# A change to a kernel

A Trainium2 kernel in raw Bass. Each change is traced through the code before it is run; then its result is given, and at the end why.

## The inputs

From the reference program:

~~~python
kernel_name = 'mk_gnn_preln_d1_gnn_r64_0878eb'
_drawn_inputs = setup_inputs
def setup_inputs(seed: int=0):
    np.random.seed(seed)
    _w = jnp.asarray
    def _rec_inputs():
        import jax
        import jax.numpy as jnp
        _gk = jax.random.key(seed)
        x = -0.000202 + 1 * jax.random.normal(jax.random.fold_in(_gk, 1), (100000, 64), jnp.float32)
        src = jax.random.randint(jax.random.fold_in(_gk, 2), (25000,), 0, 100000, jnp.int32)
        dst = jax.random.randint(jax.random.fold_in(_gk, 3), (25000,), 0, 100000, jnp.int32)
        _o = jnp.argsort(dst, stable=True)
        src = src[_o]
        dst = dst[_o]
        edge_attr_32 = 0.000189758 + 1.00013 * jax.random.normal(jax.random.fold_in(_gk, 11), (25000, 32), jnp.float32)
        return (x, src, dst, edge_attr_32)
    x, src, dst, edge_attr_32 = _rec_inputs()
    def _L0_gnn_setup():
        import jax, jax.numpy as jnp
        import numpy as np
        N_NODES = 100000
        N_EDGES = 25000
        NODE_F = 64
        EDGE_F = 32
        BN_EPS = 1e-05
        key = jax.random.key(seed)
        ks = jax.random.split(key, 8)
        in_dim = 2 * NODE_F + EDGE_F
        scale = 1.0 / np.sqrt(in_dim)
        return {'node_attrs': jax.random.normal(ks[0], (N_NODES, NODE_F), jnp.float32), 'edge_index': jax.random.randint(ks[1], (2, N_EDGES), 0, N_NODES, jnp.int64), 'edge_attrs': jax.random.normal(ks[2], (N_EDGES, EDGE_F), jnp.float32), 'W_f': jax.random.normal(ks[3], (in_dim, NODE_F), jnp.float32) * scale, 'b_f': jnp.zeros((NODE_F,), jnp.float32), 'W_s': jax.random.normal(ks[4], (in_dim, NODE_F), jnp.float32) * scale, 'b_s': jnp.zeros((NODE_F,), jnp.float32), 'gamma': jnp.ones((NODE_F,), jnp.float32), 'beta': jnp.zeros((NODE_F,), jnp.float32)}
    _L0_gnn_all = _L0_gnn_setup()
    _L0_gnn_in = {k: v for k, v in _L0_gnn_all.items() if k in ('W_f', 'b_f', 'W_s', 'b_s', 'gamma', 'beta')}
    del _L0_gnn_all
    return {'x': x, 'src': src, 'dst': dst, 'edge_attr_32': edge_attr_32, 'L0_gnn_W_f': _L0_gnn_in['W_f'], 'L0_gnn_b_f': _L0_gnn_in['b_f'], 'L0_gnn_W_s': _L0_gnn_in['W_s'], 'L0_gnn_b_s': _L0_gnn_in['b_s'], 'L0_gnn_gamma': _L0_gnn_in['gamma'], 'L0_gnn_beta': _L0_gnn_in['beta']}
def setup_inputs(seed=0):
    import zlib
    import numpy as np
    out = dict(_drawn_inputs(seed))
    spreads = {'L0_gnn_b_f': (0.0, 0.8),
     'L0_gnn_b_s': (0.0, 0.8),
     'L0_gnn_gamma': (1.0, 0.2),
     'L0_gnn_beta': (0.0, 0.1)}
    factors = {}
    for name, (base, spread) in spreads.items():
        noise = np.random.default_rng([zlib.crc32(name.encode()), seed]).standard_normal(out[name].shape)
        drawn = base * np.exp(spread * noise) if base else spread * noise
        out[name] = jnp.asarray(drawn.astype(out[name].dtype))
    for name, factor in factors.items():
        out[name] = (out[name] * factor).astype(out[name].dtype)
    return out
~~~

## The kernel

This version passes the check below. Parts that the changes do not touch are left out, as marked.

~~~python
from contextlib import ExitStack
import concourse.bass as bass
from concourse import mybir
F32 = mybir.dt.float32
BF16 = mybir.dt.bfloat16
I32 = mybir.dt.int32
ALU = mybir.AluOpType
ACT = mybir.ActivationFunctionType
AX = mybir.AxisListType
P = 128
NODES, EDGES, F, EF = 100000, 25000, 64, 32
EPS = 1e-5
TILES = 4
GATHERED = 2 * TILES
BULK = 16
ROWS = GATHERED + BULK
E_COLS = EDGES // P
E_REST = EDGES - P * E_COLS
ALL_TILES = E_COLS + 1
GROUPS = ALL_TILES // TILES
# ... lines 21 to 23 left out
LAST_ROWS = N_ROWS - BULK * LAST
UNROLL = 6
ITERS = LAST // UNROLL
SKEW = 4
# ... lines 28 to 41 stand in the diff
K_BLK = 32
BLOCKS = [(r, min(S_BLK, SPILL * BULK - r)) for r in range(0, SPILL * BULK, S_BLK)]
SPILLED_BLOCKS = len(BLOCKS)
BLOCKS += [(r, min(K_BLK, N_ROWS - r)) for r in range(SPILL * BULK, N_ROWS, K_BLK)]
# ... lines 46 to 57 left out
SPLIT = 3
class Group:
    def __init__(self, it, off):
        self.it, self.off = it, off
    def back(self, n):
        return Group(self.it, self.off - n)
    @property
    def known(self):
        return isinstance(self.it, int)
    @property
    def n(self):
        return self.it * UNROLL + self.off
    def slot(self, ring):
        return self.off % ring
    def uses(self, ring):
        return self.it * (UNROLL // ring) + self.off // ring
    def exists(self):
        return not self.known or 0 <= self.n < GROUPS
    def nodes(self):
        return not self.known or SKEW <= self.n < STEPS
    @property
    def first_row(self):
        return 0 if self.exists() else GATHERED
    @property
    def end_row(self):
        return ROWS if self.nodes() else GATHERED
def wait_group(eng, sem, g, per=1):
    if not g.known or g.n >= 0:
        eng.wait_ge(sem, per * (g.n + 1) if per > 1 else g.n + 1)
def in_steps(g):
    return not g.known or 0 <= g.n < STEPS
def run_groups(eng, step, extra):
    for u in range(UNROLL):
        step(Group(0, u))
    with eng.Fori(1, ITERS) as it:
        for u in range(UNROLL):
            step(Group(it, u))
    for u in range(GROUPS - LAST + extra):
        step(Group(ITERS, u))
def build(nc, x, src, dst, ea, w_f, b_f, w_s, b_s, gamma, beta, out, msgs, y_spill):
    x_rows = x[0:P * N_ROWS, :].rearrange("(p r) f -> p r f", p=P)
# ... lines 99 to 104 stand in the diff
        def keep(name, shape, dt=F32):
            return outer.enter_context(nc.sbuf_tensor(name, shape, dt))
        y_kept = keep("y_kept", [P, KEPT_ROWS, F])
        ones = keep("ones", [P, P])
        ident = keep("ident", [P, P])
# ... lines 110 to 120 stand in the diff
            return ctx.enter_context(nc.sbuf_tensor(name, shape, dt))
        def ps(name, shape):
            return ctx.enter_context(nc.psum_tensor(name, shape, F32))
        ids = sb("ids", [P, 2, ALL_TILES], I32)
        src_f = sb("src_f", [P, ALL_TILES])
# ... lines 126 to 133 stand in the diff
        b_part = sb("b_part", [SPLIT, SPLIT, 2 * F], BF16)
# ... lines 135 to 148 stand in the diff
        row_lnv = sb("row_lnv", [P, ROWS])
        z_t = sb("z_t", [P, TILES, P])
        ea_t = sb("ea_t", [P, P])
# ... lines 152 to 160 stand in the diff
        gap = sb("gap", [P, TILES])
        moved = sb("moved", [P, TILES])
        target = sb("target", [P, UNROLL, TILES], I32)
# ... lines 164 to 175 stand in the diff
        w_loaded = sem("w_loaded")
        w_cleared = sem("w_cleared")
        masks_set = sem("masks_set")
        masks_made = sem("masks_made")
        consts = sem("consts")
        prep = sem("prep")
# ... lines 182 to 189 stand in the diff
        centred = sem("centred")
        squared = sem("squared")
        ssq_done = sem("ssq_done")
# ... lines 193 to 198 stand in the diff
        ea_copied = sem("ea_copied")
        z_turned = sem("z_turned")
        z_copied = sem("z_copied")
        v_done = sem("v_done")
        spl_steps = sem("spl_steps")
        spl_done = sem("spl_done")
# ... lines 205 to 211 stand in the diff
        later_done = sem("later_done")
        comb_done = sem("comb_done")
# ... lines 214 to 221 left out
        X_LAST, EA_LAST = 2, 3
        block = ctx.enter_context(nc.Block(no_gpsimd_drain=True))
        @block.sync
        def _(sp):
            for c, v in enumerate((src, dst)):
                sp.dma_start(ids[:, c, 0:E_COLS],
                             v[0:P * E_COLS].rearrange("(p t) -> p t", p=P)).then_inc(ids_main, 16)
            for c, v in enumerate((src, dst)):
                sp.dma_start(ids[0:E_REST, c, E_COLS:ALL_TILES],
                             v[P * E_COLS:EDGES].rearrange("(p t) -> p t", t=1)).then_inc(ids_rest, 16)
                sp.dma_start(ids[E_REST:P, c, E_COLS:ALL_TILES],
                             v[0:P - E_REST].rearrange("(p t) -> p t", t=1)).then_inc(ids_rest, 16)
            sp.wait_ge(w_cleared, 1)
            for c, (w, b) in enumerate(((w_f, b_f), (w_s, b_s))):
                cols = slice(c * F, (c + 1) * F)
                sp.dma_start(w_z[0:F, cols], w[0:F, :]).then_inc(w_loaded, 16)
                sp.dma_start(w_z[F:2 * F, cols], w[F:2 * F, :]).then_inc(w_loaded, 16)
                for j in range(TILES):
                    sp.dma_start(w_e[j * EF:(j + 1) * EF, j, cols], w[2 * F:2 * F + EF, :]).then_inc(w_loaded, 16)
                sp.dma_start(b_row[:, cols], b.rearrange("(a f) -> a f", a=1).to_broadcast([SPLIT, F])
# ... lines 242 to 248 stand in the diff
                    sp.dma_start(xn[0:N_REST, slot, LAST_ROWS, :],
                                 x[P * N_ROWS:NODES, :]).then_inc(x_loaded[slot], 16)
                else:
# ... lines 252 to 259 stand in the diff
                    sp.dma_start(eas[0:E_REST, slot, TILES - 1, :],
                                 ea[P * E_COLS:EDGES, :]).then_inc(ea_loaded[slot], 16)
                    sp.dma_start(eas[E_REST:P, slot, TILES - 1, :],
                                 ea[0:P - E_REST, :]).then_inc(ea_loaded[slot], 16)
# ... lines 264 to 270 stand in the diff
                    load_edges(g)
            whole = N_ROWS // BULK * BULK
            def zero_table(u):
                n = whole // ZERO_PARTS
                sp.dma_start(m_rows[:, u * n:(u + 1) * n, :].rearrange("p (n r) f -> p n (r f)", r=BULK),
                              zeros[:, :].unsqueeze(1).to_broadcast([P, n // BULK, BULK * F])
                              ).then_inc(table_zeroed, 16)
                if u == ZERO_PARTS - 1:
                    sp.dma_start(m_rows[:, whole:N_ROWS, :],
                                  zeros[:, 0:(N_ROWS - whole) * F].rearrange("p (r f) -> p r f", f=F)
                                  ).then_inc(table_zeroed, 16)
                    over = (N_REST + DUMP) // 96
                    sp.dma_start(msgs[P * N_ROWS:NODES + DUMP, :].rearrange("(p r) f -> p (r f)", p=96),
                                  zeros[0:96, 0:over * F]).then_inc(table_zeroed, 16)
            for u in range(SLOTS):
                load(Group(0, u))
            sp.wait_ge(zeros_set, 1)
            done = ZERO_EARLY
            for u in range(SLOTS, UNROLL + 1):
                end = min(ZERO_PARTS, 2 * ZERO_EARLY + 1 + 3 * (u - SLOTS))
                for k in range(done, end):
                    zero_table(k)
                done = end
                if u < UNROLL:
                    load(Group(0, u))
            with sp.Fori(1, ITERS) as it:
                for u in range(UNROLL):
                    load(Group(it, u))
            for u in range(GROUPS - LAST + SKEW):
                load(Group(ITERS, u))
        @block.gpsimd
        def _(pool):
            pool.sem_inc(slots_free, UNROLL - 1)
            pool.memset(ident[:, :], 0.0).then_inc(masks_set, 1)
            pool.memset(upto[:, :], 1.0).then_inc(masks_set, 1)
            pool.wait_ge(masks_set, 2)
            pool.affine_select(out=ident[:, :], in_=ident[:, :], compare_op=ALU.not_equal, fill=1.0,
                               base=0, pattern=[[-1, P]], channel_multiplier=1).then_inc(masks_made, 1)
            pool.affine_select(out=upto[:, :], in_=upto[:, :], compare_op=ALU.is_ge, fill=0.0,
                               base=0, pattern=[[-1, P]], channel_multiplier=1).then_inc(masks_made, 1)
            def gather(n, tiles):
                if n >= G_SLOTS:
                    pool.wait_ge(centred, n - G_SLOTS + 1)
                for j in tiles:
                    for c in range(2):
                        pool.indirect_dma_start(
                            xg[:, n % G_SLOTS, 2 * j + c, :], None, x,
                            bass.IndirectOffsetOnAxis(ap=ids[:, c, n * TILES + j:n * TILES + j + 1], axis=0),
                        ).then_inc(gathered[n % G_SLOTS], 16)
            def accumulate(n):
# ... lines 321 to 324 left out
                pool.sem_inc(slots_free, 1)
                for j in range(TILES):
                    pool.indirect_dma_start(
                        msgs, bass.IndirectOffsetOnAxis(ap=target[:, n % UNROLL, j:j + 1], axis=0),
                        comb[:, n % UNROLL, j, :], None, compute_op=ALU.add,
# ... lines 330 to 347 left out
            pool.wait_ge(accumulated, 16 * ALL_TILES)
        @block.vector
        def _(dve):
            dve.memset(zeros[:, :], 0.0).then_inc(zeros_set, 1)
            dve.memset(w_e[:, :, :], 0.0).then_inc(w_cleared, 1)
            dve.wait_ge(ids_main, 32)
            dve.wait_ge(ids_rest, 64)
            dve.memset(ones[:, :], 1.0)
# ... lines 356 to 361 stand in the diff
                dve.tensor_scalar(dump_row[:, j:j + 1], small[:, 0:1], float(NODES + P * j - 1), None, ALU.add)
            dve.tensor_scalar(small[:, 1:2], small[:, 0:1], float(E_REST) + 0.5, None, ALU.is_lt)
            dve.tensor_scalar(small[:, 2:3], small[:, 0:1], float(NODES + TILES * P - 1), None, ALU.add)
            dve.tensor_copy(src_f[:, :], ids[:, 0, :]).then_inc(prep, 1)
            dve.wait_ge(prep, 2)
            dve.tensor_scalar(real[:, :], ones[:, :], small[:, 1:2], None, ALU.mult)
            dve.tensor_tensor(small[:, 3:4], src_f[:, E_COLS:ALL_TILES], small[:, 2:3],
                              ALU.subtract).then_inc(prep, 1)
            dve.wait_ge(prep, 3)
# ... lines 371 to 388 stand in the diff
                n = rows.stop - rows.start
                return dve.scalar_tensor_tensor(
                    out=xc[:, g.slot(2), rows, :], in0=row_sum[:, rows].unsqueeze(2).to_broadcast([P, n, F]),
                    scalar=-1.0 / F, in1=x_of, op0=ALU.mult, op1=ALU.add)
            def centre_nodes(g):
                slot, rows = g.slot(SLOTS), slice(GATHERED, ROWS)
                extra = 16 * (X_LAST - 1) if g.known and g.n == STEPS - 1 else 0
                dve.wait_ge(x_loaded[slot], 16 * (g.uses(SLOTS) - len(range(slot, SKEW, SLOTS))) + 16 + extra)
                wait_group(dve, centred, g.back(1))
                dve.tensor_reduce(row_sum[:, rows], xn[:, slot, :, :], AX.X, ALU.add).then_inc(nodes_summed, 1)
                wait_group(dve, nodes_summed, g.back(SKEW))
                wait_group(dve, y_done, g.back(2))
                ins = less_mean(g, rows, xn[:, slot, :, :])
                if not g.exists():
                    ins.then_inc(centred, 1)
            def centre_edges(g):
                slot, rows = g.slot(G_SLOTS), slice(0, GATHERED)
                dve.wait_ge(gathered[slot], 16 * GATHERED * g.uses(G_SLOTS) + 16 * GATHERED)
                wait_group(dve, centred, g.back(1))
                dve.tensor_reduce(row_sum[:, rows], xg[:, slot, :, :], AX.X, ALU.add).then_inc(edges_summed, 1)
                wait_group(dve, edges_summed, g)
                wait_group(dve, z_turned, g.back(2))
                less_mean(g, rows, xg[:, slot, :, :]).then_inc(centred, 1)
            def sum_squares(g):
                wait_group(dve, squared, g)
                wait_group(dve, lnv_done, g.back(1))
# ... lines 415 to 426 stand in the diff
                rows = own[:, g.slot(UNROLL), :]
                wait_group(dve, same_done, g)
                wait_group(dve, not_later_done, g)
                dve.tensor_tensor(later[:, :], matches[:, :], no_later[:, :], ALU.subtract).then_inc(later_done, 1)
                wait_group(dve, moved_done, g.back(1))
                dve.tensor_tensor(gap[:, :], dump_row[:, :], rows, ALU.subtract).then_inc(gap_done, 1)
# ... lines 433 to 435 left out
                dve.scalar_tensor_tensor(out=moved[:, :], in0=later[:, :], scalar=0.5, in1=gap[:, :],
                                         op0=ALU.is_gt, op1=ALU.mult).then_inc(moved_done, 1)
                wait_group(dve, moved_done, g)
                wait_group(dve, slots_free, g)
                dve.tensor_tensor(target[:, g.slot(UNROLL), :], moved[:, :], rows, ALU.add).then_inc(target_done, 1)
            def softplus(g):
                wait_group(dve, spl_done, g)
                wait_group(dve, msg_done, g.back(1))
                wait_group(dve, gate_done, g.back(1))
                dve.scalar_tensor_tensor(out=soft[:, :, :], in0=ps_v[g.slot(2)][:, :, :], scalar=0.0, in1=spl[:, :, :],
# ... lines 446 to 472 stand in the diff
                wait_group(dve, gate_done, g)
                wait_group(dve, comb_done, g.back(1))
                dve.tensor_tensor(msg[:, :, :], gate[:, :, :], soft[:, :, F:2 * F], ALU.mult).then_inc(msg_done, 1)
            def step(g, spill):
                if g.back(3).exists():
                    message(g.back(3))
                if g.back(-1).exists():
# ... lines 480 to 484 left out
                if g.back(3).exists():
# ... lines 486 to 488 left out
                for part in range(TILES):
                    if g.back(2).exists():
                        count_not_later(g.back(2), part)
                    if in_steps(g.back(1)):
                        residual(g.back(1), spill, part)
                if g.back(2).exists():
# ... lines 495 to 514 stand in the diff
                else:
                    ins = dve.scalar_tensor_tensor(out=b_cast[:, :], in0=b_part[:, k, :],
# ... lines 517 to 523 stand in the diff
            with dve.Fori(1, first_kept) as it:
                for u in range(UNROLL):
                    step(Group(it, u), True)
            with dve.Fori(first_kept, ITERS) as it:
                for u in range(UNROLL):
# ... lines 529 to 533 left out
                              ALU.add).then_inc(sum_kept, 1)
        @block.scalar
        def _(act):
# ... lines 537 to 548 stand in the diff
                rows = slice(g.first_row, g.end_row)
                act.activation(sq[:, rows, :], xc[:, g.slot(2), rows, :], ACT.Square).then_inc(squared, 1)
            def rstd(g):
                wait_group(act, ssq_done, g)
                wait_group(act, rstd_done, g.back(1))
                rows = slice(g.first_row, g.end_row)
                act.activation(row_lnv[:, rows], row_ssq[:, rows], ACT.Ln, bias=eps_col[:, 0:1],
                               scale=1.0 / F).then_inc(lnv_done, 1)
                wait_group(act, lnv_done, g)
                wait_group(act, h_done, g.back(1))
                act.activation(row_rstd[:, rows], row_lnv[:, rows], ACT.Exp, scale=-0.5).then_inc(rstd_done, 1)
            def gates(g):
                wait_group(act, soft_done, g)
                wait_group(act, msg_done, g.back(1))
                act.activation(gate[:, :, :], soft[:, :, 0:F], ACT.Exp, scale=-1.0).then_inc(gate_done, 1)
            def copy_turned(g):
                wait_group(act, ea_turned, g)
                wait_group(act, v_done, g.back(1))
                act.activation(ea_t[:, :], ps_e, ACT.Copy).then_inc(ea_copied, 1)
                wait_group(act, z_turned, g)
                act.activation(z_t[:, :, :], ps_z[:, :, :], ACT.Copy).then_inc(z_copied, 1)
            def softplus_log(g):
                wait_group(act, v_done, g)
                wait_group(act, soft_done, g.back(1))
                act.activation(spl[:, :, :], ps_v[g.slot(2)][:, :, :], ACT.Abs).then_inc(spl_steps, 1)
                act.wait_ge(spl_steps, 2 * g.n + 1)
                act.activation(spl[:, :, :], spl[:, :, :], ACT.Exp, scale=-1.0).then_inc(spl_steps, 1)
# ... lines 576 to 585 stand in the diff
                wait_group(act, later_done, g.back(1))
                for b in range(TILES):
                    ins = act.activation(same[:, b, b:TILES, :], same[:, b, b:TILES, :], ACT.Relu, scale=-1.0,
                                         bias=one_col[:, 0:1], accum_out=matches[:, b:b + 1])
                ins.then_inc(same_done, 1)
            def copy_comb(g):
                wait_group(act, comb_done, g)
                wait_group(act, slots_free, g)
                act.activation(comb[:, g.slot(UNROLL), :, :], ps_c, ACT.Copy).then_inc(comb_copied, 1)
            def spill(g):
                wait_group(act, y_done, g)
                row = (g.n - SKEW) * BULK
                act.dma_start(y_spill[:, bass.ds(row, BULK), :],
                              y_kept[:, bass.ds(row, BULK), :]).then_inc(spilled, 16)
            def step(g, spills):
                if in_steps(g.back(1)):
                    rstd(g.back(1))
                if g.back(2).exists():
                    softplus_log(g.back(2))
                if g.back(3).exists():
                    copy_comb(g.back(3))
                if g.back(1).exists():
                    copy_turned(g.back(1))
                if g.back(2).exists():
                    gates(g.back(2))
                if g.back(2).exists():
                    same_source(g.back(2))
                if spills and g.back(1).nodes():
                    spill(g.back(1))
                if in_steps(g):
                    square(g)
            for u in range(UNROLL):
                step(Group(0, u), True)
            first_kept = (SPILL + 1 + SKEW) // UNROLL
            with act.Fori(1, first_kept) as it:
                for u in range(UNROLL):
                    step(Group(it, u), True)
            with act.Fori(first_kept, ITERS) as it:
                for u in range(UNROLL):
                    step(Group(it, u), False)
            for u in range(STEPS - LAST + 1):
                step(Group(ITERS, u), False)
            act.wait_ge(spilled, 16 * SPILL)
        @block.tensor
# ... lines 630 to 654 stand in the diff
                for j in range(TILES):
                    ins = pe.transpose(ps_z[:, j, :],
                                       xc[:, g.slot(2), 2 * j:2 * j + 2, :].rearrange("p c f -> p (c f)"),
                                       ident[:, :])
                ins.then_inc(z_turned, 1)
            def products(g):
# ... lines 661 to 664 left out
                pe.matmul(v[:, :, :], ones_r[:, :], b_cast[:, :].unsqueeze(1).to_broadcast([SPLIT, TILES, 2 * F]),
                          start=True, stop=True)
                pe.matmul(v[:, :, :], ea_t[:, :], w_e[:, :, :], start=False, stop=True, skip_group_check=True)
                for j in range(TILES):
                    ins = pe.matmul(v[:, j, :], z_t[:, j, :], w_z[:, :], start=False, stop=True,
                                    skip_group_check=True)
                ins.then_inc(v_done, 1)
            def combine(g):
                wait_group(pe, same_done, g)
                wait_group(pe, msg_done, g)
                wait_group(pe, comb_copied, g.back(1))
                for j in range(TILES):
                    for b in range(j + 1):
                        pe.matmul(ps_c[:, j, :], same[:, b, j, :], msg[:, b, :], start=(b == 0), stop=(b == j))
                last = g.known and g.n == LAST
                whole = TILES - 1 if last else TILES
                ins = pe.matmul(ps_sum[:, 0:whole, :], ones[:, :], msg[:, 0:whole, :], start=False, stop=True,
                                skip_group_check=True)
                if last:
                    ins = pe.matmul(ps_sum[:, whole, :], real[:, :], msg[:, whole, :], start=False, stop=True,
                                    skip_group_check=True)
                ins.then_inc(comb_done, 1)
            def step(g):
                if g.back(3).exists():
                    combine(g.back(3))
                if g.back(1).exists():
# ... lines 691 to 697 stand in the diff
        def sb(name, shape, dt=F32):
            return ctx.enter_context(nc.sbuf_tensor(name, shape, dt))
# ... lines 700 to 710 left out
        scale = sb("scale", [P, F])
        shift = sb("shift", [P, F])
        part = sb("part", [P, SPLIT, F], BF16)
# ... lines 714 to 756 left out
        assert sum(n for _, n, _ in LAST_PIECES) == BLOCKS[-1][1]
# ... lines 758 to 775 left out
        assert len(order) == NB
        rest_row = (LAST - SPILL) * BULK + LAST_ROWS
# ... lines 778 to 793 left out
        def y_of(b):
            n = BLOCKS[b][1]
            r0 = BLOCKS[b if b >= SPILLED_BLOCKS else order[takes[b]]][0] - SPILL * BULK
            return y_kept[:, r0:r0 + n, :]
# ... lines 798 to 810 left out
        for _, _, n in y_parts:
            bank_of.append(sum((m + BANK_ROWS - 1) // BANK_ROWS for _, _, m in y_parts[:len(bank_of)]) % PSUM_BANKS)
            assert bank_of[-1] * BANK_ROWS + n <= PSUM_BANKS * BANK_ROWS
# ... lines 814 to 821 left out
        def _(sp):
            for b, (r0, _) in enumerate(BLOCKS):
                if M_BUFS <= b < NB - 1:
                    sp.wait_ge(rows_squared, chunks_of(b - M_BUFS))
                    sp.wait_ge(block_crossed, b - M_BUFS + 1)
                for j, (r, n, _) in enumerate(pieces(b)):
                    sp.dma_start(m_scan(b, r, n), m_rows[:, r0 + r:r0 + r + n, :]
                                 ).then_inc(last_loaded[j] if b == NB - 1 else m_loaded[b % M_BUFS], 16)
            def load_y(b):
                r0, _ = BLOCKS[b]
                for r, n in y_pieces(b):
                    sp.wait_ge(y_copied, len([k for k, (i, rk, _) in enumerate(y_parts)
                                              if i < takes[b] or i == takes[b] and rk < r + n]))
                    sp.dma_start(y_of(b)[:, r:r + n, :], y_spill[:, r0 + r:r0 + r + n, :]).then_inc(y_loaded[b], 16)
            for b in y_loads[:Y_AHEAD]:
                load_y(b)
            for k, i in enumerate(in_ring[M_BUFS:]):
                r0, n = BLOCKS[order[i]]
                sp.wait_ge(stored[buf_of(i)], 16 * stores_of(in_ring[k]))
                sp.dma_start(m_buf[:, buf_of(i), 0:n, :], m_rows[:, r0:r0 + n, :]).then_inc(m_loaded[buf_of(i)], 16)
# ... lines 842 to 844 left out
        def _(act):
            act.dma_start(m_rest[:, :], msgs[P * N_ROWS:NODES, :]).then_inc(rest_loaded, 16)
            for to, row in ((gam, gamma), (bet, beta)):
                act.dma_start(to[:, :], row.rearrange("(a f) -> a f", a=1).to_broadcast([P, F])
                              ).then_inc(affine_loaded, 16)
            def copy_y(k):
# ... lines 851 to 853 left out
                act.activation(ps_y(k), y_of(order[i])[:, r:r + n, :], ACT.Copy).then_inc(y_copied, 1)
# ... lines 855 to 862 left out
            assert held_by(Y_FIRST) == 0 and not banks(Y_FIRST) & {SQ_BANKS[(len(chunks) - 1) % len(ps_sq)], PSUM_BANKS - 1}
# ... lines 864 to 868 left out
            act.activation(var[:, :], lnv[:, :], ACT.Exp, scale=-0.5).then_inc(rstd_ready, 1)
# ... lines 870 to 888 left out
        def _(pe):
            def clear(bank):
                return pe.matmul(ps_all[:, bank * BANK_ROWS:(bank + 1) * BANK_ROWS, :], ones_b[:, :],
                                 blank[:, :].unsqueeze(1).to_broadcast([SPLIT, BANK_ROWS, F]),
                                 start=True, stop=True, skip_group_check=True)
            def add_row(k, weights, row):
                _, _, n = y_parts[k]
                pe.wait_ge(y_copied, k + 1)
                for c in range(0, n, BANK_ROWS):
                    w = min(BANK_ROWS, n - c)
                    ins = pe.matmul(ps_y(k)[:, c:c + w, :], weights, row.unsqueeze(1).to_broadcast([row.shape[0], w, F]),
                                    start=False, stop=True, skip_group_check=True)
                ins.then_inc(y_summed, 1)
            def cross(rows, w, start):
                return pe.matmul(ps_gram[0:w, 0:w], rows, rows, start=start, stop=True, skip_group_check=True)
            pe.wait_ge(blank_set, 1)
            for bank in range(PSUM_BANKS - 1):
                ins = clear(bank)
            ins.then_inc(banks_blank, 1)
            begun = False
            for b in range(NB):
                for j, (r0, n, q) in enumerate(pieces(b)):
                    if q < n:
                        wait_piece(pe, b, j)
                    for r in range(r0 + q, r0 + n, 2):
                        w = min(2, r0 + n - r)
                        ins = cross(m_scan(b, r, w).rearrange("p r f -> p (r f)"), w * F, not begun)
                        begun = True
                ins.then_inc(block_crossed, 1)
# ... lines 918 to 936 left out
        def _(pool):
            pool.wait_ge(shift_ready, 1)
            for k in range(SPLIT):
                pool.tensor_copy(part[:, k, :], shift[:, :] if k == 0 else left[:, k, :]).then_inc(split_steps, 1)
                pool.wait_ge(split_steps, 1 + 2 * k)
                if k < SPLIT - 1:
                    pool.tensor_tensor(left[:, k + 1, :], shift[:, :] if k == 0 else left[:, k, :], part[:, k, :],
                                       ALU.subtract).then_inc(split_steps, 1)
# ... lines 945 to 953 left out
        def _(dve):
# ... lines 955 to 957 left out
            dve.tensor_scalar(mean[:, :], msg_sum[:, :], 1.0 / NODES, None, ALU.mult).then_inc(chain, 1)
            dve.wait_ge(chain, 1)
            dve.tensor_tensor(mean2[:, :], mean[:, :], mean[:, :], ALU.mult).then_inc(chain, 1)
# ... lines 961 to 981 left out
            dve.tensor_tensor(gram_diag[:, :, :].rearrange("p r f -> p (r f)"), ps_gram, ident[:, :],
                              ALU.mult).then_inc(diag_taken, 1)
# ... lines 984 to 989 left out
            dve.scalar_tensor_tensor(out=var[:, :], in0=ps_tot, scalar=1.0 / NODES, in1=mean2[:, :],
                                     op0=ALU.mult, op1=ALU.subtract).then_inc(var_ready, 1)
            dve.wait_ge(rstd_ready, 1)
            dve.wait_ge(affine_loaded, 32)
            dve.tensor_tensor(scale[:, :], var[:, :], gam[:, :], ALU.mult).then_inc(scale_ready, 1)
            dve.wait_ge(scale_ready, 1)
            dve.tensor_tensor(mean2[:, :], mean[:, :], scale[:, :], ALU.mult).then_inc(chain, 1)
            dve.wait_ge(mean_taken, BETA_PARTS)
            for k, (i, r, n) in enumerate(y_parts):
                m = m_out(i, r, n)
                wait_m(dve, i)
                dve.tensor_tensor(m, m, scale[:, :].unsqueeze(1).to_broadcast([P, n, F]), ALU.mult).then_inc(scaled, 1)
                if k == 0:
                    dve.wait_ge(chain, 3)
                    dve.tensor_tensor(shift[:, :], bet[:, :], mean2[:, :], ALU.subtract).then_inc(shift_ready, 1)
# ... lines 1005 to 1007 left out
            dve.tensor_tensor(m_rest[:, :], m_rest[:, :], scale[0:N_REST, :], ALU.mult).then_inc(rest_done, 1)
            dve.wait_ge(rest_done, 1)
            dve.tensor_tensor(m_rest[:, :], m_rest[:, :], y_kept[0:N_REST, rest_row, :], ALU.add).then_inc(rest_done, 1)
# ... lines 1011 to 1014 left out
def kernel(**inputs):
# ... lines 1016 to 1025 left out
    msgs = nc.dram_tensor("msgs_dram", (NODES + DUMP, F), F32, kind="Internal").ap()
    y_spill = nc.dram_tensor("y_spill_dram", (P, SPILL * BULK, F), F32, kind="Internal").ap()
# ... lines 1028 to 1030 left out
~~~

## The check

Each version is built for the chip and then run in the instruction-level simulator with its race detector on. The run must end, and the outputs must be finite and agree with the reference within bounds. A version can fail by a data race, a semaphore race, a deadlock, NaN or inf, wrong values, a read of memory that it has not written, or a refusal by the build. The simulator fills memory that was never written with NaN and refuses most reads of bytes that still belong to an earlier tile.

## Change 1, to the kernel above

~~~diff
--- before.py
+++ after.py
@@ -28,14 +28,18 @@
 STEPS = GROUPS + SKEW
 SLOTS = 3
 G_SLOTS = 6
+S_SLOTS = 3
+E_SLOTS = 6
 SPILL = 19
 KEPT_ROWS = (GROUPS - SPILL) * BULK
 ACC_FIRST = 8
 CATCH_UP = (16, 24, 32, 40)
 ZERO_PARTS = 16
 ZERO_EARLY = 5
+ZERO_FIRST = 2
 DUMP = (TILES + 1) * P
 assert ALL_TILES == TILES * GROUPS and ITERS * UNROLL == LAST and UNROLL % SLOTS == 0 and UNROLL % G_SLOTS == 0
+assert UNROLL % S_SLOTS == 0
 assert 0 < LAST_ROWS < BULK
 assert (SPILL + 1 + SKEW) % UNROLL == 0
 S_BLK = 32
@@ -99,6 +103,7 @@
     ea_tiles = ea[0:P * E_COLS, :].rearrange("(p t) f -> p t f", p=P)
     m_rows = msgs[0:P * N_ROWS, :].rearrange("(p r) f -> p r f", p=P)
     out_rows = out[0:P * N_ROWS, :].rearrange("(p r) f -> p r f", p=P)
+    src_rows = nc.dram_tensor("src_rows_dram", (ALL_TILES * P,), F32, kind="Internal").ap()
     with ExitStack() as outer:
         def sem(name):
             return outer.enter_context(nc.semaphore(name))
@@ -110,11 +115,11 @@
         eps_col = keep("eps_col", [P, 1])
         one_col = keep("one_col", [P, 1])
         msg_sum = keep("msg_sum", [P, F])
-        stage_one(nc, sem, x, src, dst, ea, w_f, b_f, w_s, b_s, msgs, y_spill,
+        stage_one(nc, sem, x, src, dst, ea, w_f, b_f, w_s, b_s, msgs, y_spill, src_rows,
                   x_rows, ea_tiles, m_rows, y_kept, ones, ident, eps_col, one_col, msg_sum)
         stage_two(nc, sem, msgs, y_spill, gamma, beta, out, m_rows, out_rows,
                   y_kept, ones, ident, eps_col, msg_sum)
-def stage_one(nc, sem, x, src, dst, ea, w_f, b_f, w_s, b_s, msgs, y_spill,
+def stage_one(nc, sem, x, src, dst, ea, w_f, b_f, w_s, b_s, msgs, y_spill, src_rows,
               x_rows, ea_tiles, m_rows, y_kept, ones, ident, eps_col, one_col, msg_sum):
     with ExitStack() as ctx:
         def sb(name, shape, dt=F32):
@@ -126,8 +131,7 @@
         dump_row = sb("dump_row", [P, TILES])
         small = sb("small", [P, 4])
         real = sb("real", [P, P])
-        upto = sb("upto", [P, P])
-        zeros = sb("zeros", [P, BULK * F])
+        zeros = y_kept[:, KEPT_ROWS - BULK:KEPT_ROWS, :].rearrange("p r f -> p (r f)")
         w_z = sb("w_z", [P, 2 * F])
         w_e = sb("w_e", [P, TILES, 2 * F])
         b_row = sb("b_row", [SPLIT, 2 * F])
@@ -135,14 +139,11 @@
         b_left = sb("b_left", [SPLIT, SPLIT, 2 * F])
         b_cast = sb("b_cast", [SPLIT, 2 * F], BF16)
         ones_r = sb("ones_r", [SPLIT, P], BF16)
-        ident_b = sb("ident_b", [P, P], BF16)
-        src_b = sb("src_b", [P, 2, ALL_TILES], BF16)
-        src_l = sb("src_l", [P, ALL_TILES])
-        own_b = sb("own_b", [P, UNROLL, 2, TILES], BF16)
+        src_all = sb("src_all", [P, S_SLOTS, TILES, P])
         own = sb("own", [P, UNROLL, TILES])
         xg = sb("xg", [P, G_SLOTS, GATHERED, F])
         xn = sb("xn", [P, SLOTS, BULK, F])
-        eas = sb("eas", [P, SLOTS, TILES, EF])
+        eas = sb("eas", [P, E_SLOTS, TILES, EF])
         xc = sb("xc", [P, 2, ROWS, F])
         sq = sb("sq", [P, ROWS, F])
         row_ssq = sb("row_ssq", [P, ROWS])
@@ -152,9 +153,11 @@
         spl = sb("spl", [P, TILES, 2 * F])
         soft = sb("soft", [P, TILES, 2 * F])
         gate = sb("gate", [P, TILES, F])
+        ids_turned = gate[:, :, :].rearrange("p (h t) f -> p h (t f)", h=2)
         msg = sb("msg", [P, TILES, F])
         same = sb("same", [P, TILES, TILES, P])
-        not_later = sb("not_later", [P, TILES, P])
+        upto = same[:, 0, 0, :]
+        not_later = sb("not_later", [P, TILES, P], BF16)
         matches = sb("matches", [P, TILES])
         no_later = sb("no_later", [P, TILES])
         later = sb("later", [P, TILES])
@@ -164,12 +167,15 @@
         comb = sb("comb", [P, UNROLL, TILES, F])
         ps_z = ps("ps_z", [P, TILES, P])
         ps_v = [ps(f"ps_v{i}", [P, TILES, 2 * F]) for i in range(2)]
-        ps_src = ps("ps_src", [P, TILES, P])
+        bank_k = ps("bank_k", [P, TILES, P])
+        ps_upto = bank_k[:, 0, :]
+        ps_ids = bank_k[:, 1:3, :]
         bank_c = ps("bank_c", [P, TILES * F + P])
         ps_c = bank_c[:, 0:TILES * F].rearrange("p (t f) -> p t f", f=F)
         ps_e = bank_c[:, TILES * F:TILES * F + P]
         ps_sum = ps("ps_sum", [P, TILES, F])
-        row_sum = ps("row_sum", [P, ROWS])
+        row_sum = bank_k[:, 3, 0:ROWS]
+        ps_h = ps("ps_h", [P, BULK // 2, F])
         row_rstd = ps("row_rstd", [P, ROWS])
         ids_main = sem("ids_main")
         ids_rest = sem("ids_rest")
@@ -182,8 +188,14 @@
         zeros_set = sem("zeros_set")
         table_zeroed = sem("table_zeroed")
         x_loaded = [sem(f"x_loaded{i}") for i in range(SLOTS)]
-        ea_loaded = [sem(f"ea_loaded{i}") for i in range(SLOTS)]
+        ea_loaded = [sem(f"ea_loaded{i}") for i in range(E_SLOTS)]
         gathered = [sem(f"gathered{i}") for i in range(G_SLOTS)]
+        src_loaded = [sem(f"src_loaded{i}") for i in range(S_SLOTS)]
+        upto_set = sem("upto_set")
+        ids_ready = sem("ids_ready")
+        ids_moved = sem("ids_moved")
+        ids_copied = sem("ids_copied")
+        rows_stored = sem("rows_stored")
         own_staged = sem("own_staged")
         nodes_summed = sem("nodes_summed")
         edges_summed = sem("edges_summed")
@@ -193,6 +205,8 @@
         lnv_done = sem("lnv_done")
         rstd_done = sem("rstd_done")
         h_done = sem("h_done")
+        half_scaled = sem("half_scaled")
+        half_added = sem("half_added")
         y_done = sem("y_done")
         spilled = sem("spilled")
         ea_turned = sem("ea_turned")
@@ -205,7 +219,6 @@
         soft_done = sem("soft_done")
         gate_done = sem("gate_done")
         msg_done = sem("msg_done")
-        src_spread = sem("src_spread")
         same_done = sem("same_done")
         same_steps = sem("same_steps")
         not_later_done = sem("not_later_done")
@@ -242,7 +255,8 @@
                              ).then_inc(w_loaded, 16)
             def load_nodes(g):
                 slot = g.slot(SLOTS)
-                wait_group(sp, y_done, g.back(SLOTS))
+                if not g.known or g.n >= SKEW + SLOTS:
+                    wait_group(sp, y_done, g.back(SLOTS))
                 if g.known and g.n == STEPS - 1:
                     sp.dma_start(xn[:, slot, 0:LAST_ROWS, :],
                                  x_rows[:, BULK * LAST:N_ROWS, :]).then_inc(x_loaded[slot], 16)
@@ -252,8 +266,8 @@
                     sp.dma_start(xn[:, slot, :, :],
                                  x_rows[:, bass.ds((g.n - SKEW) * BULK, BULK), :]).then_inc(x_loaded[slot], 16)
             def load_edges(g):
-                slot = g.slot(SLOTS)
-                wait_group(sp, ea_turned, g.back(SLOTS))
+                slot = g.slot(E_SLOTS)
+                wait_group(sp, ea_turned, g.back(E_SLOTS))
                 if g.known and g.n == LAST:
                     sp.dma_start(eas[:, slot, 0:TILES - 1, :],
                                  ea_tiles[:, E_COLS - TILES + 1:E_COLS, :]).then_inc(ea_loaded[slot], 16)
@@ -264,7 +278,15 @@
                 else:
                     sp.dma_start(eas[:, slot, :, :],
                                  ea_tiles[:, bass.ds(g.n * TILES, TILES), :]).then_inc(ea_loaded[slot], 16)
+            def load_sources(g):
+                wait_group(sp, same_done, g.back(S_SLOTS))
+                wait_group(sp, not_later_done, g.back(S_SLOTS))
+                sp.dma_start(src_all[:, g.slot(S_SLOTS), :, :].rearrange("p t e -> p (t e)"),
+                             src_rows[bass.ds(g.n * TILES * P, TILES * P)].rearrange("(a n) -> a n", a=1)
+                             .to_broadcast([P, TILES * P])).then_inc(src_loaded[g.slot(S_SLOTS)], 16)
             def load(g):
+                if g.back(S_SLOTS).exists() and not (g.known and g.n < 2 * S_SLOTS):
+                    load_sources(g.back(S_SLOTS))
                 if g.nodes():
                     load_nodes(g)
                 if g.exists():
@@ -356,6 +378,7 @@
             dve.memset(one_col[:, :], 1.0)
             dve.memset(eps_col[:, :], EPS).then_inc(consts, 1)
             dve.wait_ge(masks_made, 2)
+            dve.tensor_copy(ps_upto, upto[:, :]).then_inc(upto_set, 1)
             dve.tensor_reduce(small[:, 0:1], upto[:, :], AX.X, ALU.add).then_inc(prep, 1)
             dve.wait_ge(prep, 1)
             for j in range(TILES):
@@ -371,18 +394,10 @@
             dve.tensor_scalar(src_f[:, E_COLS:ALL_TILES], small[:, 3:4], small[:, 1:2], small[:, 2:3],
                               ALU.mult, ALU.add).then_inc(prep, 1)
             dve.wait_ge(prep, 4)
-            dve.tensor_copy(ident_b[:, :], ident[:, :])
-            dve.tensor_copy(src_b[:, 0, :], src_f[:, :]).then_inc(prep, 1)
-            dve.wait_ge(prep, 5)
-            dve.tensor_tensor(src_l[:, :], src_f[:, :], src_b[:, 0, :], ALU.subtract).then_inc(prep, 1)
-            dve.wait_ge(prep, 6)
-            dve.tensor_copy(src_b[:, 1, :], src_l[:, :]).then_inc(prep, 1)
-            dve.wait_ge(prep, 7)
-            dve.tensor_copy(own_b[:, 0, :, :], src_b[:, :, 0:TILES])
+            dve.sem_inc(ids_ready, 1)
             dve.tensor_copy(own[:, 0, :], src_f[:, 0:TILES]).then_inc(own_staged, 1)
             def stage_sources(g):
                 wait_group(dve, target_done, g.back(UNROLL))
-                dve.tensor_copy(own_b[:, g.slot(UNROLL), :, :], src_b[:, :, bass.ds(g.n * TILES, TILES)])
                 dve.tensor_copy(own[:, g.slot(UNROLL), :],
                                 src_f[:, bass.ds(g.n * TILES, TILES)]).then_inc(own_staged, 1)
             def less_mean(g, rows, x_of):
@@ -415,12 +430,13 @@
                 rows = slice(g.first_row, g.end_row)
                 dve.tensor_reduce(row_ssq[:, rows], sq[:, rows, :], AX.X, ALU.add).then_inc(ssq_done, 1)
             def count_not_later(g, b):
+                slot = g.slot(S_SLOTS)
                 if b == 0:
-                    wait_group(dve, src_spread, g)
+                    dve.wait_ge(src_loaded[slot], 16 * g.uses(S_SLOTS) + 16)
                     wait_group(dve, later_done, g.back(1))
                 ins = dve.scalar_tensor_tensor(
-                    out=not_later[:, b, :], in0=ps_src[:, b, :], scalar=own[:, g.slot(UNROLL), b:b + 1],
-                    in1=upto[:, :], op0=ALU.is_equal, op1=ALU.mult, accum_out=no_later[:, b:b + 1])
+                    out=not_later[:, b, :], in0=src_all[:, slot, b, :], scalar=own[:, g.slot(UNROLL), b:b + 1],
+                    in1=ps_upto, op0=ALU.is_equal, op1=ALU.mult, accum_out=no_later[:, b:b + 1])
                 if b == TILES - 1:
                     ins.then_inc(not_later_done, 1)
             def targets(g):
@@ -446,27 +462,41 @@
                                          op0=ALU.max, op1=ALU.add).then_inc(soft_done, 1)
             def normalise(g):
                 wait_group(dve, rstd_done, g)
-                rows = slice(g.first_row, g.end_row)
-                h = xc[:, g.slot(2), rows, :]
+                if not g.exists():
+                    dve.sem_inc(h_done, 1)
+                    return
+                h = xc[:, g.slot(2), 0:GATHERED, :]
                 dve.scalar_tensor_tensor(out=h, in0=h, scalar=0.0,
-                                         in1=row_rstd[:, rows].unsqueeze(2)
-                                         .to_broadcast([P, g.end_row - g.first_row, F]),
+                                         in1=row_rstd[:, 0:GATHERED].unsqueeze(2).to_broadcast([P, GATHERED, F]),
                                          op0=ALU.max, op1=ALU.mult).then_inc(h_done, 1)
+            def normalise_nodes(g, half):
+                n = BULK // 2
+                rows = slice(GATHERED + half * n, GATHERED + (half + 1) * n)
+                if half:
+                    wait_group(dve, half_added, g.back(SKEW))
+                else:
+                    wait_group(dve, y_done, g.back(1))
+                dve.scalar_tensor_tensor(out=ps_h[:, :, :], in0=xc[:, g.slot(2), rows, :], scalar=0.0,
+                                         in1=row_rstd[:, rows].unsqueeze(2).to_broadcast([P, n, F]),
+                                         op0=ALU.max, op1=ALU.mult).then_inc(half_scaled, 1)
             def residual(g, spill, part):
                 if not g.nodes():
                     if part == TILES - 1:
                         dve.sem_inc(y_done, 1)
                     return
-                if part == 0:
-                    wait_group(dve, h_done, g)
-                    if not spill:
-                        dve.wait_ge(spilled, 16 * SPILL)
+                half, piece = divmod(part, 2)
+                if part == 0 and not spill:
+                    dve.wait_ge(spilled, 16 * SPILL)
+                if piece == 0:
+                    normalise_nodes(g, half)
+                    dve.wait_ge(half_scaled, 2 * (g.n - SKEW) + 1 + half)
                 n = BULK // TILES
                 row = (g.n - SKEW) * BULK - (0 if spill else SPILL * BULK) + part * n
-                rows = slice(GATHERED + part * n, GATHERED + (part + 1) * n)
                 of_x = slice(part * n, (part + 1) * n)
-                ins = dve.tensor_tensor(y_kept[:, bass.ds(row, n), :], xc[:, g.slot(2), rows, :],
+                ins = dve.tensor_tensor(y_kept[:, bass.ds(row, n), :], ps_h[:, piece * n:(piece + 1) * n, :],
                                         xn[:, g.slot(SLOTS), of_x, :], ALU.add)
+                if part == 1:
+                    ins.then_inc(half_added, 1)
                 if part == TILES - 1:
                     ins.then_inc(y_done, 1)
             def message(g):
@@ -495,20 +525,21 @@
                     softplus(g.back(2))
                 if in_steps(g) and g.exists():
                     centre_edges(g)
+            dve.wait_ge(ids_copied, 1)
             step(Group(0, 0), True)
             dve.wait_ge(w_loaded, 16 * (4 + 2 * TILES + 2))
             dve.tensor_scalar(w_z[:, 0:F], w_z[:, 0:F], -1.0, None, ALU.mult)
             dve.tensor_scalar(w_e[:, :, 0:F], w_e[:, :, 0:F], -1.0, None, ALU.mult)
             dve.tensor_scalar(b_row[:, 0:F], b_row[:, 0:F], -1.0, None, ALU.mult).then_inc(prep, 1)
             dve.memset(ones_r[:, :], 1.0)
-            dve.wait_ge(prep, 8)
+            dve.wait_ge(prep, 5)
             for k in range(SPLIT):
                 dve.tensor_copy(b_part[:, k, :], b_row[:, :] if k == 0 else b_left[:, k, :]).then_inc(prep, 1)
-                dve.wait_ge(prep, 9 + 2 * k)
+                dve.wait_ge(prep, 6 + 2 * k)
                 if k < SPLIT - 1:
                     dve.tensor_tensor(b_left[:, k + 1, :], b_row[:, :] if k == 0 else b_left[:, k, :],
                                       b_part[:, k, :], ALU.subtract).then_inc(prep, 1)
-                    dve.wait_ge(prep, 10 + 2 * k)
+                    dve.wait_ge(prep, 7 + 2 * k)
             for k in range(SPLIT):
                 if k == 0:
                     ins = dve.tensor_scalar(b_cast[:, :], b_part[:, k, :], ident[0:SPLIT, k:k + 1], None, ALU.mult)
@@ -517,7 +548,7 @@
                                                    scalar=ident[0:SPLIT, k:k + 1], in1=b_cast[:, :],
                                                    op0=ALU.mult, op1=ALU.add)
                 ins.then_inc(prep, 1)
-                dve.wait_ge(prep, 14 + k)
+                dve.wait_ge(prep, 11 + k)
             for u in range(1, UNROLL):
                 step(Group(0, u), True)
             first_kept = (SPILL + 1 + SKEW) // UNROLL
@@ -537,12 +568,30 @@
             act.wait_ge(ids_main, 32)
             act.wait_ge(zeros_set, 1)
             n_zero = N_ROWS // BULK * BULK // ZERO_PARTS
-            for k in range(ZERO_EARLY):
+            def zero_table(k):
                 act.dma_start(m_rows[:, k * n_zero:(k + 1) * n_zero, :].rearrange("p (n r) f -> p n (r f)", r=BULK),
                               zeros[:, :].unsqueeze(1).to_broadcast([P, n_zero // BULK, BULK * F])
                               ).then_inc(table_zeroed, 16)
+            for k in range(ZERO_FIRST):
+                zero_table(k)
             act.preload_act_table_set("natural_log_exp_and_others")
             act.wait_ge(consts, 1)
+            act.wait_ge(ids_moved, 1)
+            act.activation(ids_turned[:, 0, :], ps_ids[:, 0, :], ACT.Copy)
+            act.activation(ids_turned[0:ALL_TILES - P, 1, :], ps_ids[0:ALL_TILES - P, 1, :], ACT.Copy
+                           ).then_inc(ids_copied, 1)
+            act.wait_ge(ids_copied, 1)
+            act.dma_start(src_rows[0:P * P].rearrange("(t e) -> t e", e=P), ids_turned[:, 0, :]
+                          ).then_inc(rows_stored, 16)
+            act.dma_start(src_rows[P * P:ALL_TILES * P].rearrange("(t e) -> t e", e=P),
+                          ids_turned[0:ALL_TILES - P, 1, :]).then_inc(rows_stored, 16)
+            act.wait_ge(rows_stored, 32)
+            for g in range(S_SLOTS):
+                act.dma_start(src_all[:, g, :, :].rearrange("p t e -> p (t e)"),
+                              src_rows[g * TILES * P:(g + 1) * TILES * P].rearrange("(a n) -> a n", a=1)
+                              .to_broadcast([P, TILES * P])).then_inc(src_loaded[g], 16)
+            for k in range(ZERO_FIRST, ZERO_EARLY):
+                zero_table(k)
             def square(g):
                 wait_group(act, centred, g)
                 wait_group(act, ssq_done, g.back(1))
@@ -576,10 +625,12 @@
                 act.wait_ge(spl_steps, 2 * g.n + 2)
                 act.activation(spl[:, :, :], spl[:, :, :], ACT.Ln, bias=one_col[:, 0:1]).then_inc(spl_done, 1)
             def same_source(g):
-                wait_group(act, src_spread, g)
+                slot = g.slot(S_SLOTS)
+                act.wait_ge(src_loaded[slot], 16 * g.uses(S_SLOTS) + 16)
+                wait_group(act, own_staged, g)
                 wait_group(act, comb_done, g.back(1))
                 for b in range(TILES):
-                    ins = act.activation(same[:, b, b:TILES, :], ps_src[:, b:TILES, :], ACT.Abs, scale=-1.0,
+                    ins = act.activation(same[:, b, b:TILES, :], src_all[:, slot, b:TILES, :], ACT.Abs, scale=-1.0,
                                          bias=own[:, g.slot(UNROLL), b:b + 1])
                 ins.then_inc(same_steps, 1)
                 wait_group(act, same_steps, g)
@@ -630,25 +681,20 @@
         def _(pe):
             pe.wait_ge(masks_made, 2)
             pe.wait_ge(consts, 1)
-            pe.wait_ge(prep, 16)
+            pe.wait_ge(upto_set, 1)
+            pe.wait_ge(ids_ready, 1)
+            pe.transpose(ps_ids[:, 0, :], src_f[:, 0:P], ident[:, :])
+            pe.transpose(ps_ids[0:ALL_TILES - P, 1, :], src_f[:, P:ALL_TILES], ident[:, :]).then_inc(ids_moved, 1)
+            pe.wait_ge(prep, 13)
             pe.matmul(ps_sum[:, :, :].rearrange("p t f -> p (t f)"), zeros[:, 0:P], zeros[:, 0:TILES * F], start=True, stop=True,
                       skip_group_check=True).then_inc(sum_started, 1)
             def turn_edges(g):
                 extra = 16 * (EA_LAST - 1) if g.known and g.n == LAST else 0
-                pe.wait_ge(ea_loaded[g.slot(SLOTS)], 16 * g.uses(SLOTS) + 16 + extra)
+                pe.wait_ge(ea_loaded[g.slot(E_SLOTS)], 16 * g.uses(E_SLOTS) + 16 + extra)
                 wait_group(pe, ea_copied, g.back(1))
                 wait_group(pe, comb_copied, g.back(2))
-                pe.transpose(ps_e, eas[:, g.slot(SLOTS), :, :].rearrange("p t f -> p (t f)"),
+                pe.transpose(ps_e, eas[:, g.slot(E_SLOTS), :, :].rearrange("p t f -> p (t f)"),
                              ident[:, :]).then_inc(ea_turned, 1)
-            def spread_sources(g):
-                wait_group(pe, same_done, g.back(1))
-                wait_group(pe, not_later_done, g.back(1))
-                wait_group(pe, own_staged, g)
-                for j in range(TILES):
-                    for c in range(2):
-                        ins = pe.matmul(ps_src[:, j, :], own_b[:, g.slot(UNROLL), c, j:j + 1].to_broadcast([P, P]),
-                                        ident_b[:, :], start=(c == 0), stop=(c == 1))
-                ins.then_inc(src_spread, 1)
             def turn_z(g):
                 wait_group(pe, h_done, g)
                 wait_group(pe, z_copied, g.back(1))
@@ -691,7 +737,6 @@
                     turn_z(g.back(1))
                     turn_edges(g.back(1))
                     products(g.back(1))
-                    spread_sources(g.back(1))
             run_groups(pe, step, 3)
 def stage_two(nc, sem, msgs, y_spill, gamma, beta, out, m_rows, out_rows, y_kept, ones, ident, eps_col, msg_sum):
     with ExitStack() as ctx:
~~~

### Trace

1. The diff in order.
 - Constants: `S_SLOTS = 3`, `E_SLOTS = 6`, `ZERO_FIRST = 2`, one assert.
 - `src_rows`: DRAM vector of 196*128 = 25088 floats, passed to `stage_one`.
 - SBUF: `zeros` becomes the last 16 rows of `y_kept`; `upto` becomes `same[:, 0, 0, :]`; `ids_turned` views `gate`; `src_all` is new; `eas` has 6 slots; `not_later` is BF16; the bf16 source splits are gone.
 - PSUM: `bank_k` holds `ps_upto`, `ps_ids` and `row_sum`; `ps_h` is new; `ps_src` is gone.
 - Semaphores: `src_loaded`, `upto_set`, `ids_ready`, `ids_moved`, `ids_copied`, `rows_stored`, `half_scaled`, `half_added`; six `ea_loaded`; `src_spread` removed.
 - SP: weaker `load_nodes` wait, deeper `load_edges` ring, new `load_sources`.
 - Vector: prep renumbered, `count_not_later` operands, `normalise` split, `residual` through `ps_h`, a wait on `ids_copied`.
 - Scalar: zero DMAs split around the source staging; `same_source` reads `src_all`.
 - Tensor: two transposes at the start; `spread_sources` removed.

2. Sizes. Here `GROUPS` = 49, `LAST` = 48, `STEPS` = 53, `KEPT_ROWS` = 480. Added SBUF per partition: `src_all` 6144 + `eas` 1536 = 7680 B. Removed: 512 + 4096 + 256 + 784 + 784 + 96 + 1024 = 7552 B. Growth is 128 B. The stage-one total over printed tensors: outer 124168; ids to `ones_r` 8784; `src_all` and `own` 6240; `xg`, `xn`, `eas`, `xc` 39936; `sq` to `ea_t` 8896; `spl` to `msg` 6144; `same` and `not_later` 9216; the rest 6320. Sum 209704 B, against about 208 KiB. About 3,100 B remain, more than 32-byte rounding of the few small tensors takes. PSUM: `ps_z` 1, `ps_v` 2, `bank_k` 1 (exactly 2048 B), `bank_c` 1, `ps_sum` 1, `ps_h` 1 (8*64*4 = 2048 B), `row_rstd` 1: eight banks.

3. Does prep still count? Values 1 to 4 are the id steps, then `b_row` makes 5 (`wait 5`). The split loop makes 6, 7, 8, 9, 10 with waits `6 + 2k` and `7 + 2k` at exactly those values. The cast loop makes 11, 12, 13, and PE waits for 13. Consistent.

4. Startup cycle? PE waits `upto_set`, `ids_ready` (after `dve.wait_ge(prep, 4)`), transposes, raises `ids_moved`; ACT copies and raises `ids_copied`; DVE waits that before `step(Group(0, 0), True)`. DVE needs nothing from PE before `ids_ready`, and PE waits for prep 13 only after the transposes. No cycle.

5. Can `bank_k` collide? The Trainium skill's PSUM page says two engines in one bank and quadrant at once is an error, even at different columns. DVE writes `ps_upto` before `upto_set`; PE writes afterwards; ACT reads after `ids_moved`; DVE touches `row_sum` only after `ids_copied`. Later in stage one only DVE uses the bank, since `spread_sources` is gone. The transposes clear written bits, not the `ps_upto` data. Closed.

6. Are the transposed ids right? `ps_ids[t, 0, e] = src_f[e, t]`; the second transpose gives 196 - 128 = 68 rows. The stores put tile t at `src_rows[t*128]`, 16384 + 8704 = 25088 elements. `src_all[p, slot, t, e]` is then the source of edge e in tile 4n+t, the layout `ps_src` had. ACT waits `rows_stored` for 32 before loading groups 0, 1, 2. The `gate` view is read by the stores before that wait, and `gates` writes only afterwards.

7. The `src_all` ring. `load(6)` handles group 3: slot 0, waits `same_done` and `not_later_done` for 1. In the loop at it = 4, u = 2, n = 26, group 23 goes to slot 2 and waits for group 20's counts, 21. `load(51)` handles group 48; `load(52)` gives 49, which does not exist. Consumers wait `16 * uses + 16`: group 0 for 16, group 3 for 32, group 48 for 272. Can SP's increment overtake a pending wait? Both consumers passed the old value before raising the two counts SP waits on, so no. SP's read of `src_rows` follows the ACT stores through `same_done`. Does SP block itself? At n the wait concerns group n-6, done by step n-4, while the data is needed at step n-1; closed.

8. `eas`: group 48 has slot 0, uses 8, wait 16*8 + 16 + 32 = 176, and slot 0 received eight loads of 16 plus three. For back(1) at offset 0, `-1 % 6` = 5 and uses = it - 1. In `load_nodes`, groups 4 and 5 now skip the wait; these are first uses of slots 1 and 2. Group 6 is in the loop and still waits for `y_done` 4.

9. `zeros` inside `y_kept`. Rows 464 to 479. Spilled groups write rows below 19*16 = 304; kept group n starts at (n-4)*16 - 304, so n = 23 begins at 0 and n = 52 at 464, the only overlap. Are all zero DMAs finished by then? `targets(48)` needs `slots_free` 49, so pool has begun 44 accumulations. The lines holding pool's `table_zeroed` wait are left out; accumulating into the table needs one first. PE's read of `zeros` precedes every product that the messages depend on.

10. `upto` inside `same`: DVE's two reads precede `upto_set` and prep 1; ACT's first write of `same` waits for `ids_moved`, then `own_staged`, both later. `own` at slot reuse waits `target_done`, which follows `same_done`.

11. Does `h_done` now free `row_rstd` too early? It rises after the edge rows only, while `normalise_nodes(g)` reads node rows later; `rstd(g+1)` on ACT waits `h_done` of g. It also waits `ssq_done` of g+1. For an edge group, `centred` of g+1 is raised by `centre_edges(g+1)` at the end of DVE's step, after `residual(g)`; `sum_squares(g+1)` must come in a later step. In the tail `centre_nodes` raises it, and its position in the step is left out; the same step body is used, so `sum_squares` still stands a step later. DVE has by then waited `half_scaled` for both halves, so both reads are complete. Closed.

12. `ps_h` trips. Group 4: half 0 waits `y_done` 4, `half_scaled` 1; parts 0 and 1 read rows 0-3 and 4-7; part 1 raises `half_added` to 1, which half 1 waits for; `half_scaled` 2; parts 2 and 3. Group 20: `half_scaled` 33, 34, `half_added` 17. Group 52: 97, 98, `half_added` 49. `xc` reuse waits `y_done` of g-2, after both reads.

13. Does `dve.sem_inc(h_done, 1)` for group 49 overtake group 48's? DVE first waits `rstd_done` 50, which ACT raises after waiting `h_done` 49. Ordered.

14. Operand legality. `count_not_later` has one PSUM tensor input (`ps_upto`), as have `normalise_nodes` (`row_rstd`) and `residual` (`ps_h`). PSUM outputs are fp32. `not_later` in BF16 holds only 0 and 1; the sum goes to fp32 `no_later`. A builder objection to the BF16 output seems unlikely, but the Trainium skill does not say.

15. Weighing. No fault stands. The riskiest new access is `normalise_nodes` reading `row_rstd` after `h_done`; `wait_group(act, ssq_done, g)` closes it. Next is `zeros` in `y_kept`, resting on an unseen table wait. The forecast is a pass.

Verdict before the run: it passes the check (chance of passing: 83 in 100).

### Result

The version passed the check. It also gave the right result on a Trainium2 chip.

## Why change 1 passed

A near version failed with a data race:

~~~text
PsumBankConflict: PSUM bank conflict (core 0): DVE WRITE(bank_k) and the earlier PE WRITE(bank_k) both use PSUM bank 3, partitions 0-31, and nothing orders them: the earlier instruction is PE instruction #2 and engine DVE is only synchronized with PE instructions through #0.
Prior Instruction I-5152 :  PE Matmult out=[dt.float32@bank_k_set+256:[[512, 68], [1, 128]]] in=[dt.float32@ident_set:[[128, 128], [1, 128]], dt.float32@src_f_set+128:[[196, 128], [1, 68]]] start_tensor_calc=True stop_tensor_calc=True is_transpose=True tile_size=(128, 128) tile_position=(0, 0)  update:S[ids_moved]++1
[cut]
~~~

From that version to this one:

~~~diff
--- before.py
+++ after.py
@@ -526,4 +526,5 @@
                 if in_steps(g) and g.exists():
                     centre_edges(g)
+            dve.wait_ge(ids_copied, 1)
             step(Group(0, 0), True)
             dve.wait_ge(w_loaded, 16 * (4 + 2 * TILES + 2))
~~~

The place most open to a break is `bank_k`. The change puts `ps_upto`, `ps_ids` and `row_sum` in one PSUM bank, so the PE transposes and the DVE row sums now share it. PE is held after DVE's first write by `pe.wait_ge(upto_set, 1)`. The return order is `dve.wait_ge(ids_copied, 1)` before `step(Group(0, 0), True)`: ACT raises `ids_copied` only after `act.wait_ge(ids_moved, 1)` and its copies, and the second transpose raises `ids_moved`. DVE's first `row_sum` write therefore follows both transposes and both ACT reads. After that only DVE uses the bank in stage one.

The near version lacks exactly that line. Its message names DVE WRITE(bank_k) against PE instruction #2, the transpose with output `[512, 68]` at `bank_k_set+256` that updates `ids_moved`, with DVE synchronized to PE only through #0. The DVE instruction is cut off; likely it is the `tensor_reduce` into `row_sum` in `centre_edges(Group 0)`.

The rule comes from the message and the Trainium skill's PSUM page: two engines may not be in one bank and quadrant at once, even at different columns. The version also ran right on a chip.

The trace in hindsight. The forecast was right. Step 5 decided it: it took `bank_k` as one bank shared by three engines and closed it with "DVE touches `row_sum` only after `ids_copied`", the very order the near version lacks; step 4 had placed that wait before `step(Group(0, 0), True)`. Step 15 ranks `row_rstd` as the riskiest access, while the near failure lay in the bank of step 5. Step 9 rests on pool's unseen wait for `table_zeroed`, and step 11 partly on the left-out place of `centre_nodes`. Step 14's doubt about the BF16 `not_later` output is settled: the build accepted it and the chip's result was right.

To carry over. When a change packs tensors used by several engines into one PSUM bank, list every engine's accesses to that bank, each return to it included, and find the wait that orders each one after the other engines' earlier accesses, even where the columns are disjoint.
